# Group norm, frequency-derived value mask, residual and flow-guided sampling projection

A Trainium2 kernel in raw Bass, and a series of changes to it. Each change is traced through the code, then its result is given.

A first block normalises the input, quantises it for the frequency analysis and projects the values into `v`. The second block walks 18 chunks of 512 columns: the tensor engine synthesises `parts` into PSUM banks 0 to 3, the scalar engine squares and roots them, and the vector engine adds the squares and takes maxima of the `queries` in banks 4 and 5. Four steps later `spread` puts a mask into PSUM, `product` multiplies it into `v`, gpsimd adds the result to `xs`, and `turn` and `leave` transpose the sum into stage buffers that sync stores to `table`. A final stage normalises again, gathers rows of `table` and projects them. Each engine runs its own ordered stream, and counting semaphores such as `s2_ready`, `x1_ready` and `stage_ready` order the streams against each other.

## The inputs

The reference program's inputs, by name, type and shape:

~~~text
x: float32 [1, 256, 96, 96]
L0_conv_Wq: float32 [256, 256]
L0_conv_bq: float32 [256]
L0_conv_Wk: float32 [256, 256]
L0_conv_bk: float32 [256]
L0_conv_Wv: float32 [256, 256]
L0_conv_bv: float32 [256]
L1_conv_Wc: float32 [256, 256]
L1_conv_bc: float32 [256]
L1_conv_Woff: float32 [4, 2, 256]
L1_conv_boff: float32 [4, 2]
L1_conv_Wwt: float32 [4, 256]
L1_conv_bwt: float32 [4]
~~~

## The kernel

This version passes the check below. Parts that the changes do not touch are left out, as marked.

~~~python
import itertools
from contextlib import ExitStack
import numpy as np
import concourse.bass as bass
from concourse import mybir
F32 = mybir.dt.float32
BF16 = mybir.dt.bfloat16
F32R = mybir.dt.float32r
U32 = mybir.dt.uint32
ALU = mybir.AluOpType
ACT = mybir.ActivationFunctionType
AX_X = mybir.AxisListType.X
ds = bass.ds
P = 128
C, H, W = 256, 96, 96
HW = H * W
CB = C // P
NT = HW // P
GROUPS = 32
PER_GROUP = C // GROUPS
EPS = 1e-5
HEADS = 4
NFLOW = 3 * HEADS
NPROJ = C + NFLOW
LEVELS = 255.0
ROUND = 1.5 * 2.0 ** 23
CHUNK = 512
NCH = HW // CHUNK
QCH = 768
NQ = HW // QCH
QT = QCH // P
CUT = int(0.05 * (H // 2))
SPLITS = 3
ROWS = 32
STACK = SPLITS * ROWS
BLOCKS = 8
THIRD = HW // 3
THIRD_TILES = THIRD // P
def bf16_bits(a):
    u = np.ascontiguousarray(a, np.float32).view(np.uint32).astype(np.uint64)
    return ((u + 0x7FFF + ((u >> 16) & 1)) >> 16).astype(np.uint16)
def from_bits(b):
    return (b.astype(np.uint32) << 16).view(np.float32)
# ... lines 44 to 49 left out
def high_bits(a):
    u = a.astype(np.float32).view(np.uint32).astype(np.uint64)
    return (((u + 0x7FF + ((u >> 12) & 1)) >> 12) << 12).astype(np.uint32).view(np.float32)
# ... lines 53 to 58 left out
    def phase(ab):
        return 2 * np.pi * ((ab[0] * yy + ab[1] * xx) % W) / W
# ... lines 61 to 96 left out
def build(nc, x, WqT, bq, WvT, bv, WpT, bp, out):
# ... lines 98 to 101 left out
    table = nc.dram_tensor("table", (HW + W, 2 * C), F32, kind="Internal").ap()
    with ExitStack() as ctx:
        def sb(name, shape, dt=F32):
            return ctx.enter_context(nc.sbuf_tensor(name, shape, dt))
        def sem(name):
            return ctx.enter_context(nc.semaphore(name))
        ps = ctx.enter_context(nc.psum_tensor("ps", [P, 8, CHUNK], F32))
# ... lines 109 to 116 left out
        def link(eng, ins):
            linked[0] += 1
            ins.then_inc(link_sem, 1)
            eng.wait_ge(link_sem, linked[0])
        col = {}
        def column(name, n=1):
            if name not in col:
                col[name] = (sum(w for _, w in col.values()), n)
            a, w = col[name]
            return small[:, a:a + w]
# ... lines 127 to 131 left out
        column("one", 1)
        column("eye3", 3)
        with ExitStack() as c0:
            def sb0(name, shape, dt=F32):
                return c0.enter_context(nc.sbuf_tensor(name, shape, dt))
            v = sb0("v", [P, CB, HW])
            pick = sb0("pick", [P, 3, C], BF16)
            mask = sb0("mask", [P, CHUNK], BF16)
            wq = sb0("wq", [P, CB, C])
            wvs = sb0("wvs", [P, CB, C])
            bqs = sb0("bqs", [P, C], BF16)
            ones = sb0("ones", [P, P], BF16)
            with ExitStack() as c1:
                def sb1(name, shape, dt=F32):
                    return c1.enter_context(nc.sbuf_tensor(name, shape, dt))
# ... lines 147 to 158 left out
                PIECES = 6
# ... lines 160 to 186 left out
                v_free = sem("v_free")
                cst_ready = sem("cst_ready")
                def q_psum(slot):
                    return ps[:, 2 * slot:2 * slot + 2, :].rearrange("p b n -> p (b n)")[:, 0:QCH]
                PRE_CHUNKS = NQ
                PRE = CB * PRE_CHUNKS
                FOURS = NQ // 4
                assert NCH - PRE_CHUNKS == CB * FOURS
                with nc.Block(no_gpsimd_drain=True) as block:
                    @block.sync
                    def _(sp):
                        n = HW // PIECES
                        for t in range(CB):
                            for i in range(PIECES):
                                sp.dma_start(xs[:, t, i * n:(i + 1) * n], x_c[t][:, i * n:(i + 1) * n]) \
                                    .then_inc(x_landed[t][i], 16)
                                if t == 0 and i == 0:
                                    sp.dma_start(group[:, :], k_["group"]).then_inc(c_landed, 16)
                                    sp.dma_start(ident[:, :], k_["ident"]).then_inc(c_landed, 16)
                        sp.dma_start(wv[:, :, :], WvT.rearrange("(t p) n -> p t n", p=P)).then_inc(w_landed, 16)
                        sp.dma_start(column("bvp"), bv).then_inc(w_landed, 16)
                        sp.dma_start(ana[:, :, :], k_["ana"].bitcast(BF16)).then_inc(ana_landed, 16)
                        sp.dma_start(identb[:, :], k_["identb"].bitcast(BF16)).then_inc(bq_landed, 16)
                        sp.dma_start(wq[:, :, :], WqT.rearrange("(t p) n -> p t n", p=P)).then_inc(bq_landed, 16)
                        sp.dma_start(wp[:, :, :], WpT.rearrange("(t p) n -> p t n", p=P)).then_inc(bq_landed, 16)
                        sp.dma_start(pick[:, :, :], k_["pick"].bitcast(BF16)).then_inc(bq_landed, 16)
                        for r in range(3):
                            sp.dma_start(bq3[r:r + 1, :], bq.rearrange("(a n) -> a n", a=1)).then_inc(bq_landed, 16)
                        sp.dma_start(column("eye3")[0:3, :], k_["ident"][0:3, 0:3]).then_inc(bq_landed, 16)
                        sp.wait_ge(bq_landed, 16 * 8)
                        sp.wait_ge(ana_landed, 16)
                    @block.vector
                    def _(dve):
                        V = nc.vector
                        V.memset(column("one"), 1.0).then_inc(cst_ready, 1)
                        V.memset(ones[:, :], 1.0).then_inc(cst_ready, 1)
                        V.memset(bqs[:, :], 0.0).then_inc(cst_ready, 1)
                        V.memset(mask[:, :], 0.0).then_inc(cst_ready, 1)
                        per = NCH // PIECES
                        for t in range(CB):
                            for i in range(PIECES):
                                dve.wait_ge(x_landed[t][i], 16)
                                for j in range(i * per, (i + 1) * per):
                                    V.bn_stats(stats[:, t, j, :], xs[:, t, j * CHUNK:(j + 1) * CHUNK]).then_inc(stats_done, 1)
                        dve.wait_ge(stats_done, NCH * CB)
                        for t in range(CB):
# ... lines 233 to 275 left out
                        def rounded(n, u):
                            dve.wait_ge(abs_free, n + (CB * NQ + 1))
                            dve.wait_ge(transposed, n + 1)
                            V.tensor_scalar(u_ring[u][:, :], t_ring[u][:, :], -0.5 + 2.0 ** -16, ROUND,
                                            ALU.add, ALU.add).then_inc(u_ready, 1)
                        def q_out(n, u):
                            dve.wait_ge(transposed, n + 3)
                            dve.wait_ge(qt_free, n + 1)
                            V.tensor_scalar(qt_ring[u][:, :, :].rearrange("p a b -> p (a b)"), q_psum(u), -ROUND, None,
                                            ALU.add).then_inc(qt_ready, 1)
# ... lines 286 to 294 left out
                    def _(pool):
                        G = nc.gpsimd
                        done = [0]
                        def chain(ins):
                            done[0] += 1
                            ins.then_inc(bias_step, 1)
                            pool.wait_ge(bias_step, done[0])
                        pool.wait_ge(bq_landed, 16 * 8)
                        pool.wait_ge(cst_ready, 4)
                        chain(G.tensor_copy(bqp[0], bq3[:, :]))
                        chain(G.tensor_tensor(bq_rest, bq3[:, :], bqp[0], ALU.subtract))
                        chain(G.tensor_copy(bqp[1], bq_rest))
                        chain(G.tensor_tensor(bq_rest, bq_rest, bqp[1], ALU.subtract))
                        chain(G.tensor_copy(bqp[2], bq_rest))
                        for i in range(3):
                            o = bq_row if i else bq_sum
                            chain(G.tensor_scalar(o, bqp[i], column("eye3")[0:3, i:i + 1], 0.0, ALU.mult, ALU.add))
                            if i:
                                chain(G.tensor_tensor(bq_sum if i == 1 else bqs[0:3, :], bq_sum, bq_row, ALU.add))
                        for t in range(CB):
                            chain(G.tensor_scalar(wp[:, t, C:C + 2 * HEADS], wp[:, t, C:C + 2 * HEADS], W / (W - 1.0), 0.0, ALU.mult, ALU.add))
                        for t in range(CB):
                            pool.wait_ge(scale_ready, t + 1)
                            with pool.Fori(0, NQ // 2) as j:
                                for u in range(2):
                                    n = j * 2 + (t * NQ + u)
                                    pool.wait_ge(abs_ready, n + (CB * NQ + 1))
                                    pool.wait_ge(u_ready, n + 1)
                                    pool.sem_inc(a_seen, 1)
                                    nc.gpsimd.tensor_scalar(t_ring[u][:, :], a_ring[u][:, :], column("less_mn")[:, t:t + 1],
                                                            column("sc")[:, t:t + 1], ALU.add, ALU.mult).then_inc(abs_free, 1)
                    @block.scalar
                    def _(act):
                        S = nc.scalar
                        act.wait_ge(std_in, 1)
                        S.activation(column("std"), column("var"), ACT.Sqrt).then_inc(std_out, 1)
                        def absolute(t, j, u):
                            S.activation(a_ring[u][:, :], xs[:, t, ds(j * (2 * QCH) + u * QCH, QCH)], ACT.Abs,
                                         scale=column("rstd")[:, t:t + 1], bias=column("nmr")[:, t:t + 1]).then_inc(abs_ready, 1)
                        def v_out(n, chunk, ob, slot):
                            act.wait_ge(v_psum, n + 1)
                            S.activation(v[:, ob, ds(chunk * CHUNK, CHUNK)], ps[:, 4 + slot, :], ACT.Identity,
                                         bias=column("bvp")[:, ob:ob + 1]).then_inc(v_free, 1)
                        half = NQ // 2
                        act.wait_ge(norm_ready, 1)
                        absolute(0, 0, 0)
                        absolute(0, 0, 1)
                        act.wait_ge(bvp_ready, 1)
                        for t in range(CB):
                            with act.Fori(0, half - 1) as j:
                                for u in range(2):
                                    n = j * 2 + (t * NQ + u)
                                    act.wait_ge(abs_free, n + 1)
                                    absolute(t, j + 1, u)
                                    v_out(n, j + t * half, u, u)
                            for u in range(2):
                                n = (t + 1) * NQ - 2 + u
                                act.wait_ge(abs_free, n + 1)
                                absolute((t + 1) % CB, 0, u)
                                v_out(n, n // 2, u, u)
                        def two_steps(t, pair):
                            nxt = (t, pair + 1) if pair + 1 < half else (t + 1, 0)
                            for u in range(2):
                                act.wait_ge(abs_free, t * NQ + 2 * pair + u + CB * NQ + 1)
                                absolute(nxt[0], nxt[1], u)
                        for i in range(CB * FOURS):
                            t, j = i // FOURS, i % FOURS
                            two_steps(t, 2 * j)
                            if i > 0:
                                v_out(PRE + i - 1, PRE_CHUNKS + i - 1, 0, 0)
                            if i < CB * FOURS - 1:
                                two_steps(t, 2 * j + 1)
                        v_out(PRE + CB * FOURS - 1, NCH - 1, 0, 0)
                    @block.tensor
                    def _(pe):
                        T = nc.tensor
                        pe.wait_ge(c_landed, 32)
                        pe.wait_ge(mean_in, CB)
                        T.matmul(ps[:, 7, 0:2], group[:, :], column("mv").rearrange("p (t k) -> p k t", k=2)[:, 0, :],
                                 start=True, stop=True).then_inc(mean_out, 1)
                        pe.wait_ge(var_in, 1)
                        T.matmul(ps[:, 7, 2:4], group[:, :], column("e"), start=True, stop=True).then_inc(var_out, 1)
                        pe.wait_ge(norm_ready, 1)
                        pe.wait_ge(w_landed, 32)
# ... lines 379 to 387 left out
                        def v_unit(n, chunk, ob):
                            pe.wait_ge(v_free, n + 1)
                            for kb in range(CB):
                                m = T.matmul(ps[:, 4 + ob, :], wvs[:, kb, ob * P:(ob + 1) * P],
                                             xs[:, kb, ds(chunk * CHUNK, CHUNK)], start=kb == 0, stop=kb == CB - 1)
                            m.then_inc(v_psum, 1)
# ... lines 394 to 396 left out
                        pe.wait_ge(ana_landed, 16)
                        def turn(n, u):
                            pe.wait_ge(u_ready, n + 3)
                            for i in range(QT):
                                m = T.transpose(q_psum(u)[:, i * P:(i + 1) * P], u_ring[u][:, i * P:(i + 1) * P], ident[:, :])
                            m.then_inc(transposed, 1)
# ... lines 403 to 423 left out
                        def coef_psum(t):
                            return ps[:, 6, t * P:(t + 1) * P]
                        def nothing(t, start):
                            T.matmul(coef_psum(t), mask[:, 0:P], mask[:, 0:P], start=start, stop=not start, skip_group_check=True)
                        pe.wait_ge(cst_ready, 4)
                        turn(0, 0)
                        for t in range(CB):
# ... lines 431 to 436 left out
            with ExitStack() as c3:
                SLOTS = 3
                stage_all = sb0("stage", [P, SLOTS, 4 * C])
                stage = [[stage_all[:, i, h * 2 * C:(h + 1) * 2 * C].rearrange("p (a c) -> p a c", a=2) for h in range(2)]
                         for i in range(SLOTS)]
                stats = sb0("stats1", [P, CB, NCH, 6])
                ones_row = sb0("ones_row", [P, P])
                bias_row = sb0("bias_row", [1, NPROJ])
                grid = sb0("grid", [P, NT, NFLOW])
                zeros = sb0("zeros", [W, C])[:, :]
                ROUNDS = NCH // 3
                TPC = CHUNK // P
                LAG = 4
                def chunk_of(n):
                    return n % 3 * ROUNDS + n // 3
                def columns(n):
                    return slice(chunk_of(n) * CHUNK, (chunk_of(n) + 1) * CHUNK)
                with ExitStack() as c2:
                    def sb2(name, shape, dt=F32):
                        return c2.enter_context(nc.sbuf_tensor(name, shape, dt))
                    sel = sb2("sel", [STACK, 2, STACK])
                    stack = sb2("stack", [STACK, 2, C], F32R)
                    syn_ring = [sb2(f"syn_ring{i}", [STACK, CHUNK], F32R) for i in range(2)]
                    sq_ring = [sb2(f"sq_ring{i}", [P, 2, CHUNK]) for i in range(2)]
                    s2_ring = [[sb2(f"s2_ring{i}{c}", [P, CHUNK]) for c in range(CB)] for i in range(2)]
                    row_max = [sb2(f"row_max{i}", [P, 3, TPC, BLOCKS]) for i in range(2)]
                    m_f = sb2("m_f", [P, TPC, BLOCKS])
                    m_r = sb2("m_r", [P, TPC, BLOCKS])
                    m_p = sb2("m_p", [P, TPC, SPLITS, BLOCKS], BF16)
                coef = sq_ring[1][0:STACK, 1, 0:C]
                sel_landed = sem("sel_landed")
                syn_landed = [sem(f"syn_landed{i}") for i in range(2)]
                coef_ready = sem("coef_ready")
                summed = sem("summed")
                stack_ready = sem("stack_ready")
                late_v_psum = sem("late_v_psum")
                late_v_out = sem("late_v_out")
                parts_ready = sem("parts_ready")
                sq_ready = sem("sq_ready")
                s2_ready = sem("s2_ready")
                root_ready = sem("root_ready")
                q_ready = sem("q_ready")
# ... lines 479 to 484 left out
                y_ready = sem("y_ready")
                x1_ready = sem("x1_ready")
                stats1_done = sem("stats1_done")
                x1_turned = sem("x1_turned")
# ... lines 489 to 492 left out
                EARLY_V = [(12, 5), (13, 7)]
                STEP_V = [(14, 6), (15, 7), (16, 6), (17, 7)]
                LATE_V = EARLY_V + STEP_V
                def late_v_of(n):
                    return max(0, chunk_of(n) - LATE_V[0][0] + 1)
                def spread_banks(n):
                    return (6, 7) if n < NCH - 3 else ((0, 1), (2, 3), (4, 5))[n - (NCH - 3)]
                def sb3(name, shape, dt=F32):
                    return c3.enter_context(nc.sbuf_tensor(name, shape, dt))
                QUAD = 4 * C
                FLOWS = slice(C, C + 2 * HEADS)
                HEADS_COLS = slice(C, NPROJ)
                SKIP = float(2 ** 20)
                PAIRS = NT // 2
                DEPTH = 5
                ON_DVE = [[(k, q) for k in range(HEADS) for q in range(n[k])] for n in ((3, 3, 2, 2), (3, 2, 2, 2))]
                ON_PE = [[(k, q) for k in range(HEADS) for q in range(4) if (k, q) not in mine] for mine in ON_DVE]
                ND = [len(mine) for mine in ON_DVE]
                NP = [len(mine) for mine in ON_PE]
                HALF = 5
                TURNS = []
# ... lines 514 to 518 left out
                PLACE = {a: i for i, a in enumerate(itertools.chain(*TURNS))}
                SIZES = [2, 4, 6] + [12] * 5
                MOST = max(SIZES)
                FIRST = [sum(SIZES[:g]) for g in range(len(SIZES))]
                assert sum(SIZES) == NT
                GROUP_OF = [g for g, n in enumerate(SIZES) for _ in range(n)]
                UP_FRONT = 3
                FLOWS_AHEAD = 20
# ... lines 527 to 544 left out
                DIAGS = 4
# ... lines 546 to 587 left out
                PE_SUM, DVE_SUM, TURNED, PROJECT = (0, 1), 2, (3, 4), (5, 6)
                def flow_bank(g):
                    return (1, 4, 5)[g] if g < UP_FRONT else 7
                def added_by(t, n):
                    return PLACE[t, n] + 1
                def last_of_head(t, k):
                    return max(n for n, (head, _) in enumerate(ON_DVE[t % 2]) if head == k)
                def landings(t):
                    return 16 * (t // DEPTH + 1)
                def diags_by(t):
                    return (t // 2) * sum(NP) + sum(NP[:t % 2 + 1])
                with nc.Block(no_gpsimd_drain=True) as block:
                    @block.sync
                    def _(sp):
                        sp.dma_start(sel[:, :, :], k_["sel"]).then_inc(sel_landed, 16)
                        sp.dma_start(bias_row[:, :], bp.rearrange("(a n) -> a n", a=1)).then_inc(grid_landed, 16)
                        sp.dma_start(grid[:, :, :], k_["grid"]).then_inc(grid_landed, 16)
                        sp.wait_ge(zeros_ready, 1)
                        sp.dma_start(table[0:W, 0:C], zeros).then_inc(edges_stored, 16)
                        sp.dma_start(table[HW:HW + W, C:2 * C], zeros).then_inc(edges_stored, 16)
                        def store(n):
                            u = n % SLOTS
                            for h in range(2):
                                sp.wait_ge(stage_ready, 2 * n + h + 1)
                                r = chunk_of(n) * CHUNK + h * 2 * P
                                sp.dma_start(table[r + W:r + W + 2 * P, 0:C].rearrange("(a p) c -> p a c", p=P),
                                             stage[u][h]).then_inc(stored[u], 16)
                                sp.dma_start(table[r:r + 2 * P, C:2 * C].rearrange("(a p) c -> p a c", p=P),
                                             stage[u][h]).then_inc(stored[u], 16)
                        for n in range(NCH):
                            store(n)
                        for p in range(PAIRS):
                            sp.wait_ge(out_ready, p + 1)
                            sp.dma_start(out_c[:, :, p * 2 * P:(p + 1) * 2 * P], xs[:, :, p * 2 * P:(p + 1) * 2 * P]) \
                                .then_inc(written, 16)
                        sp.wait_ge(written, 16 * PAIRS)
                    @block.gpsimd
                    def _(pool):
                        def synthesis(n):
                            nc.gpsimd.dma_start(syn_ring[n % 2][:, :], k_["syn"][:, columns(n)]).then_inc(syn_landed[n % 2], 16)
                        synthesis(0)
                        synthesis(1)
                        nc.gpsimd.memset(zeros, 0.0).then_inc(zeros_ready, 1)
                        pool.wait_ge(grid_landed, 32)
                        nc.gpsimd.tensor_scalar(bias_row[:, FLOWS], bias_row[:, FLOWS], W / (W - 1.0), 0.0, ALU.mult, ALU.add) \
                            .then_inc(bias_row_ready, 1)
                        for n in range(NCH + LAG):
                            if n + 2 < NCH:
                                pool.wait_ge(parts_ready, 2 * n + 2)
                                synthesis(n + 2)
                            if n < LAG:
                                continue
                            pool.wait_ge(y_ready, n - LAG + 1)
                            here = columns(n - LAG)
                            nc.gpsimd.tensor_tensor(xs[:, :, here], xs[:, :, here], v[:, :, here], ALU.add).then_inc(x1_ready, 1)
                        nc.gpsimd.memset(more[:, :, :], 0.0).then_inc(more_filled, 1)
                        for u in range(len(stored)):
                            pool.wait_ge(stored[u], 64 * (NCH // len(stored)))
                        pool.wait_ge(edges_stored, 32)
                        pool.wait_ge(more_filled, 1)
                        for t in range(NT):
                            u = t % DEPTH
                            if t in FIRST:
                                pool.wait_ge(index_ready, GROUP_OF[t] + 1)
                            for k in range(HEADS):
                                if t >= DEPTH:
                                    pool.wait_ge(added, added_by(t - DEPTH, last_of_head(t - DEPTH, k)))
                                nc.gpsimd.indirect_dma_start(quad[u][k], None, table,
                                                             bass.IndirectOffsetOnAxis(ap=index[:, t, k:k + 1], axis=0),
                                                             bounds_check=HW + W - 1, oob_is_err=False) \
                                    .then_inc(landed[u][k], 16)
                    @block.vector
                    def _(dve):
                        V = nc.vector
                        V.tensor_copy(coef, ps[0:STACK, 6, 0:CB * P]).then_inc(coef_ready, 1)
                        dve.wait_ge(summed, 1)
                        both = ps[0:STACK, 4, :].rearrange("p (a n) -> p a n", a=2)
                        link(dve, V.tensor_copy(stack[:, :, :], both))
                        r = slice(2 * ROWS, STACK)
                        V.tensor_tensor(stack[r, :, :], both[r, :, :], stack[r, :, :].bitcast(F32), ALU.subtract) \
                            .then_inc(stack_ready, 1)
                        def square_sums(n):
                            for cb in range(CB):
                                dve.wait_ge(sq_ready, 2 * n + cb + 1)
                                if n >= 2:
                                    dve.wait_ge(q_ready, 2 * (n - 2) + 2)
                                V.tensor_tensor(s2_ring[n % 2][cb][:, :], sq_ring[cb][:, 0, :], sq_ring[cb][:, 1, :],
                                                ALU.add).then_inc(s2_ready, 1)
                        def maxima(n, h):
                            dve.wait_ge(q_ready, 2 * n + h + 1)
                            if n >= 6:
                                dve.wait_ge(m_folded, 4 * (n // 3 - 1))
                            V.tensor_reduce(row_max[n // 3 % 2][:, n % 3, 2 * h:2 * h + 2, :],
                                            ps[:, 4 + h, :].rearrange("p (t g r) -> p t r g", t=2, r=BLOCKS), AX_X, ALU.max) \
                                .then_inc(max_done, 1)
# ... lines 683 to 700 left out
                        def product(n):
                            dve.wait_ge(mask_psum, n + 1)
                            if late_v_of(n):
                                dve.wait_ge(late_v_out, late_v_of(n))
                            a = spread_banks(n)[0]
                            V.scalar_tensor_tensor(v[:, :, columns(n)], ps[:, a:a + 2, :], 1.0, v[:, :, columns(n)],
                                                   ALU.add, ALU.mult).then_inc(y_ready, 1)
                        def stat(n):
                            dve.wait_ge(x1_ready, n + 1)
                            for cb in range(CB):
                                V.bn_stats(stats[:, cb, n, :], xs[:, cb, columns(n)]).then_inc(stats1_done, 1)
                        square_sums(0)
                        for n in range(NCH):
                            if n >= 1:
                                maxima(n - 1, 1)
                            if n >= 3 and n % 3 == 0:
                                fold(n // 3 - 1)
                            if n >= LAG:
                                product(n - LAG)
                            if n + 1 < NCH:
                                square_sums(n + 1)
                            maxima(n, 0)
                            if n >= LAG + 1:
                                stat(n - LAG - 1)
                        maxima(NCH - 1, 1)
                        fold(ROUNDS - 1)
                        for n in range(NCH - LAG, NCH):
                            product(n)
                            stat(n - 1)
# ... lines 730 to 759 left out
                        def pairs_of(a, i):
                            return a.rearrange("p t (k c) -> p t k c", c=2)[:, :, :, i]
# ... lines 762 to 866 left out
                    def _(act):
                        S = nc.scalar
                        def v_out(i):
                            chunk, bank = LATE_V[i]
                            act.wait_ge(late_v_psum, i + 1)
                            S.activation(v[:, 1, chunk * CHUNK:(chunk + 1) * CHUNK], ps[:, bank, :], ACT.Identity,
                                         bias=column("bvp")[:, 1:2]).then_inc(late_v_out, 1)
                        def square(n, cb):
                            act.wait_ge(parts_ready, 2 * n + cb + 1)
                            if n >= 1:
                                act.wait_ge(s2_ready, 2 * (n - 1) + cb + 1)
                            S.activation(sq_ring[cb][:, :, :], ps[:, 2 * cb:2 * cb + 2, :], ACT.Square,
                                         scale=1.0 / HW).then_inc(sq_ready, 1)
                        def root(n, cb):
                            act.wait_ge(s2_ready, 2 * n + cb + 1)
                            S.activation(s2_ring[n % 2][cb][:, :], s2_ring[n % 2][cb][:, :], ACT.Sqrt).then_inc(root_ready, 1)
                        def mask_out(r):
                            act.wait_ge(m_turned, r + 1)
                            S.copy(mask[0:SPLITS * BLOCKS, :], ps[0:SPLITS * BLOCKS, 5, 0:CHUNK // 2].bitcast(BF16)) \
                                .then_inc(mask_ready, 1)
                        def leave(n, h):
                            act.wait_ge(x1_turned, 2 * n + h + 1)
                            if h == 0 and n >= SLOTS:
                                act.wait_ge(stored[n % SLOTS], 64 * (n // SLOTS))
                            S.copy(stage[n % SLOTS][h].rearrange("p a c -> p (a c)"), ps[:, 6 + h, :]).then_inc(stage_ready, 1)
# ... lines 892 to 897 left out
                        for n in range(NCH):
# ... lines 899 to 903 left out
                            for h in range(2):
                                if n + 1 < NCH:
                                    root(n + 1, h)
                                if n >= LAG + 1:
                                    leave(n - LAG - 1, h)
                            if n < len(STEP_V):
                                v_out(len(EARLY_V) + n)
                        for h in range(2):
                            leave(NCH - LAG - 1, h)
                        mask_out(ROUNDS - 1)
                        for n in range(NCH - LAG, NCH):
                            for h in range(2):
                                leave(n, h)
                        act.wait_ge(std1_in, 1)
                        S.activation(column("mean1"), column("var1"), ACT.Sqrt).then_inc(std1_out, 1)
                        def tents(g):
                            r = slice(0, SIZES[g])
# ... lines 921 to 927 left out
                            act.wait_ge(dist_ready, 2 * g + 2)
                            S.activation(tent[:, :, r, :], tent[:, :, r, :], ACT.Relu, scale=-1.0, bias=column("one")) \
                                .then_inc(tent_ready, 1)
                        def diags(t):
# ... lines 932 to 935 left out
                            for n, (k, q) in enumerate(ON_PE[t % 2]):
                                S.activation(diag[t % DIAGS][n], ident[:, :], ACT.Copy, scale=weights[:, t, k, q:q + 1]) \
                                    .then_inc(diag_ready, 1)
                        def diag_sums(t):
                            if t >= DIAGS:
                                act.wait_ge(projected, (t - DIAGS) // 2 + 1)
                            S.activation(diag_sum[t % DIAGS], ident[:, :], ACT.Copy, scale=wsum[:, t:t + 1]).then_inc(sum_ready, 1)
                        def keep(p):
                            act.wait_ge(turned, p + 1)
# ... lines 945 to 965 left out
                    def _(pe):
                        T = nc.tensor
                        def v_unit(i):
                            chunk, bank = LATE_V[i]
                            if i >= 2:
                                pe.wait_ge(late_v_out, i - 1)
                            for kb in range(CB):
                                m = T.matmul(ps[:, bank, :], wvs[:, kb, P:2 * P], xs[:, kb, chunk * CHUNK:(chunk + 1) * CHUNK],
                                             start=kb == 0, stop=kb == CB - 1)
                            m.then_inc(late_v_psum, 1)
                        def parts(n):
                            pe.wait_ge(syn_landed[n % 2], 16 * (n // 2 + 1))
                            for cb in range(CB):
                                if n >= 1:
                                    pe.wait_ge(sq_ready, 2 * (n - 1) + cb + 1)
                                for i in range(2):
                                    m = T.matmul(ps[:, 2 * cb + i, :], stack[:, i, cb * P:(cb + 1) * P], syn_ring[n % 2][:, :],
                                                 start=True, stop=True)
                                m.then_inc(parts_ready, 1)
                        def queries(n, h):
                            pe.wait_ge(root_ready, 2 * n + 2)
                            if n >= 1:
                                pe.wait_ge(max_done, 2 * (n - 1) + h + 1)
                            for i in range(2 * h, 2 * h + 2):
                                o = ps[:, 4 + h, (i % 2) * C:(i % 2 + 1) * C]
                                T.matmul(o, ones[:, :], bqs[:, :], start=True, stop=False)
                                for kb in range(CB):
                                    m = T.matmul(o, s2_ring[n % 2][kb][:, i * P:(i + 1) * P], wq[:, kb, :], start=False,
                                                 stop=kb == CB - 1)
                            m.then_inc(q_ready, 1)
                        def mask_turn(r):
                            pe.wait_ge(m_ready, r + 1)
                            o = ps[0:SPLITS * BLOCKS, 5, 0:CHUNK // 2].bitcast(BF16)
                            for i in range(TPC):
                                m = T.transpose(o[:, i * P:(i + 1) * P], m_p[:, i, :, :].rearrange("p s b -> p (s b)"), identb[:, :])
                            m.then_inc(m_turned, 1)
                        def spread(n):
                            pe.wait_ge(mask_ready, n // 3 + 1)
                            if 2 <= n < NCH - 3:
                                pe.wait_ge(stage_ready, 2 * (n - 2) + 2)
                            elif n == 1:
                                pe.wait_ge(y_ready, 1)
                            elif n == 0:
                                pe.wait_ge(late_v_out, len(LATE_V))
                            for cb in range(CB):
                                m = T.matmul(ps[:, spread_banks(n)[cb], :], pick[:, n % 3, cb * P:(cb + 1) * P], mask[:, :],
                                             start=True, stop=True)
                            m.then_inc(mask_psum, 1)
                        def turn(n):
                            pe.wait_ge(x1_ready, n + 1)
                            if n + 1 < NCH - 3:
                                pe.wait_ge(y_ready, n + 2)
                            for h in range(2):
                                if n >= NCH - 4:
                                    pe.wait_ge(stage_ready, 2 * (n - 1) + h + 1)
                                for a in range(2):
                                    for cb in range(CB):
                                        at = chunk_of(n) * CHUNK + (2 * h + a) * P
                                        m = T.transpose(ps[:, 6 + h, a * C + cb * P:a * C + (cb + 1) * P],
                                                        xs[:, cb, at:at + P], ident[:, :])
                                m.then_inc(x1_turned, 1)
                        v_unit(0)
                        pe.wait_ge(sel_landed, 16)
                        pe.wait_ge(coef_ready, 1)
                        for i in range(2):
                            m = T.matmul(ps[0:STACK, 4, i * C:(i + 1) * C], sel[:, i, :], coef, start=True, stop=True)
                        m.then_inc(summed, 1)
                        v_unit(1)
                        pe.wait_ge(stack_ready, 1)
                        parts(0)
                        pe.wait_ge(late_v_out, 1)
                        for n in range(NCH):
                            if n + 1 < NCH:
                                parts(n + 1)
                            if n >= LAG:
                                spread(n - LAG)
                            elif n < len(STEP_V):
                                v_unit(len(EARLY_V) + n)
                            queries(n, 0)
                            if n >= 3 and n % 3 == 0:
                                mask_turn(n // 3 - 1)
                            if n >= LAG + 1:
                                turn(n - LAG - 1)
                            if n >= 3 and n % 3 == 0:
                                pe.wait_ge(mask_ready, n // 3)
                            queries(n, 1)
                        spread(NCH - LAG)
                        turn(NCH - LAG - 1)
                        mask_turn(ROUNDS - 1)
                        turn(NCH - LAG)
                        for n in range(NCH - LAG + 1, NCH):
                            spread(n)
                        for n in range(NCH - LAG + 1, NCH):
                            turn(n)
                        pe.wait_ge(mean1_in, CB)
                        T.matmul(ps[:, 0, 0:2], group[:, :], column("mv").rearrange("p (t k) -> p k t", k=2)[:, 0, :],
                                 start=True, stop=True).then_inc(mean1_out, 1)
                        pe.wait_ge(var1_in, 1)
                        T.matmul(ps[:, 0, 2:4], group[:, :], column("e"), start=True, stop=True).then_inc(var1_out, 1)
                        def flows(t):
                            g = GROUP_OF[t]
                            i = t - FIRST[g]
                            if i == 0 and g >= UP_FRONT:
                                if g == UP_FRONT:
                                    pe.wait_ge(stage_ready, 2 * NCH)
                                else:
                                    pe.wait_ge(flow_taken, g)
                            for kb in range(CB):
                                m = T.matmul(ps[:, flow_bank(g), i * NFLOW:(i + 1) * NFLOW], xs[:, kb, t * P:(t + 1) * P],
                                             wps[:, kb, C:NPROJ], start=kb == 0, stop=kb == CB - 1)
                            m.then_inc(flow_psum, 1)
                        pe.wait_ge(wps_ready, CB)
                        pe.wait_ge(x1_ready, NCH)
                        for t in range(SIZES[0]):
                            flows(t)
                        def broadcast_bias(cols, bank):
                            o = ps[:, bank, cols]
                            for kb in range(CB):
                                T.matmul(o, nmr_wide[:, kb, :], wp[:, kb, cols], start=kb == 0, stop=False)
                            T.matmul(o, ones_row[0:1, :], bias_row[:, cols], start=False, stop=True).then_inc(bias_out, 1)
                        pe.wait_ge(wide_ready, 1 + CB)
                        pe.wait_ge(bias_row_ready, 1)
# ... lines 1088 to 1139 left out
def kernel(**inputs):
# ... lines 1141 to 1153 left out
    for name, a in laid.items():
        a = np.ascontiguousarray(a)
        arrays[f"in_{name}_dram"] = a
        args.append(nc.dram_tensor(f"in_{name}_dram", a.shape, _mybir.dt.from_np(a.dtype), kind="ExternalInput").ap())
    args.append(nc.dram_tensor("out_0_dram", (1, C, H, W), _mybir.dt.from_np(np.dtype("float32")),
# ... lines 1159 to 1163 left out
~~~

## The check

Each version is built for the chip and then run in the instruction-level simulator with its race detector on. The run must end, and the outputs must be finite and agree with the reference within bounds. A version can fail by a data race (a PSUM bank conflict among them), a semaphore race, a deadlock, NaN or inf, wrong values, a read of memory that it has not written, or a refusal by the build. The simulator fills memory that was never written with NaN and refuses most reads of bytes that still belong to an earlier tile.

## Change 1, to the kernel above

~~~diff
--- before.py
+++ after.py
@@ -457,13 +457,13 @@
                     sel = sb2("sel", [STACK, 2, STACK])
                     stack = sb2("stack", [STACK, 2, C], F32R)
                     syn_ring = [sb2(f"syn_ring{i}", [STACK, CHUNK], F32R) for i in range(2)]
-                    sq_ring = [sb2(f"sq_ring{i}", [P, 2, CHUNK]) for i in range(2)]
+                    sq_ring = [sb2(f"sq_ring{i}", [P, CHUNK]) for i in range(2)]
+                    coef = sb2("coef", [STACK, C])
                     s2_ring = [[sb2(f"s2_ring{i}{c}", [P, CHUNK]) for c in range(CB)] for i in range(2)]
                     row_max = [sb2(f"row_max{i}", [P, 3, TPC, BLOCKS]) for i in range(2)]
                     m_f = sb2("m_f", [P, TPC, BLOCKS])
                     m_r = sb2("m_r", [P, TPC, BLOCKS])
                     m_p = sb2("m_p", [P, TPC, SPLITS, BLOCKS], BF16)
-                coef = sq_ring[1][0:STACK, 1, 0:C]
                 sel_landed = sem("sel_landed")
                 syn_landed = [sem(f"syn_landed{i}") for i in range(2)]
                 coef_ready = sem("coef_ready")
@@ -639,7 +639,9 @@
                                 continue
                             pool.wait_ge(y_ready, n - LAG + 1)
                             here = columns(n - LAG)
-                            nc.gpsimd.tensor_tensor(xs[:, :, here], xs[:, :, here], v[:, :, here], ALU.add).then_inc(x1_ready, 1)
+                            for cb in range(CB):
+                                nc.gpsimd.tensor_tensor(xs[:, cb, here], xs[:, cb, here], v[:, cb, here], ALU.add) \
+                                    .then_inc(x1_ready, 1)
                         nc.gpsimd.memset(more[:, :, :], 0.0).then_inc(more_filled, 1)
                         for u in range(len(stored)):
                             pool.wait_ge(stored[u], 64 * (NCH // len(stored)))
@@ -659,7 +661,7 @@
                     @block.vector
                     def _(dve):
                         V = nc.vector
-                        V.tensor_copy(coef, ps[0:STACK, 6, 0:CB * P]).then_inc(coef_ready, 1)
+                        V.tensor_copy(coef[:, :], ps[0:STACK, 6, 0:CB * P]).then_inc(coef_ready, 1)
                         dve.wait_ge(summed, 1)
                         both = ps[0:STACK, 4, :].rearrange("p (a n) -> p a n", a=2)
                         link(dve, V.tensor_copy(stack[:, :, :], both))
@@ -671,7 +673,7 @@
                                 dve.wait_ge(sq_ready, 2 * n + cb + 1)
                                 if n >= 2:
                                     dve.wait_ge(q_ready, 2 * (n - 2) + 2)
-                                V.tensor_tensor(s2_ring[n % 2][cb][:, :], sq_ring[cb][:, 0, :], sq_ring[cb][:, 1, :],
+                                V.tensor_tensor(s2_ring[n % 2][cb][:, :], sq_ring[cb][:, :], ps[:, 2 * cb + 1, :],
                                                 ALU.add).then_inc(s2_ready, 1)
                         def maxima(n, h):
                             dve.wait_ge(q_ready, 2 * n + h + 1)
@@ -706,8 +708,8 @@
                             V.scalar_tensor_tensor(v[:, :, columns(n)], ps[:, a:a + 2, :], 1.0, v[:, :, columns(n)],
                                                    ALU.add, ALU.mult).then_inc(y_ready, 1)
                         def stat(n):
-                            dve.wait_ge(x1_ready, n + 1)
                             for cb in range(CB):
+                                dve.wait_ge(x1_ready, 2 * n + cb + 1)
                                 V.bn_stats(stats[:, cb, n, :], xs[:, cb, columns(n)]).then_inc(stats1_done, 1)
                         square_sums(0)
                         for n in range(NCH):
@@ -875,8 +877,9 @@
                             act.wait_ge(parts_ready, 2 * n + cb + 1)
                             if n >= 1:
                                 act.wait_ge(s2_ready, 2 * (n - 1) + cb + 1)
-                            S.activation(sq_ring[cb][:, :, :], ps[:, 2 * cb:2 * cb + 2, :], ACT.Square,
-                                         scale=1.0 / HW).then_inc(sq_ready, 1)
+                            S.activation(sq_ring[cb][:, :], ps[:, 2 * cb, :], ACT.Square, scale=1.0 / HW)
+                            S.activation(ps[:, 2 * cb + 1, :], ps[:, 2 * cb + 1, :], ACT.Square, scale=1.0 / HW) \
+                                .then_inc(sq_ready, 1)
                         def root(n, cb):
                             act.wait_ge(s2_ready, 2 * n + cb + 1)
                             S.activation(s2_ring[n % 2][cb][:, :], s2_ring[n % 2][cb][:, :], ACT.Sqrt).then_inc(root_ready, 1)
@@ -908,10 +911,8 @@
                                     leave(n - LAG - 1, h)
                             if n < len(STEP_V):
                                 v_out(len(EARLY_V) + n)
-                        for h in range(2):
-                            leave(NCH - LAG - 1, h)
                         mask_out(ROUNDS - 1)
-                        for n in range(NCH - LAG, NCH):
+                        for n in range(NCH - LAG - 1, NCH):
                             for h in range(2):
                                 leave(n, h)
                         act.wait_ge(std1_in, 1)
@@ -977,7 +978,7 @@
                             pe.wait_ge(syn_landed[n % 2], 16 * (n // 2 + 1))
                             for cb in range(CB):
                                 if n >= 1:
-                                    pe.wait_ge(sq_ready, 2 * (n - 1) + cb + 1)
+                                    pe.wait_ge(s2_ready, 2 * (n - 1) + cb + 1)
                                 for i in range(2):
                                     m = T.matmul(ps[:, 2 * cb + i, :], stack[:, i, cb * P:(cb + 1) * P], syn_ring[n % 2][:, :],
                                                  start=True, stop=True)
@@ -1012,7 +1013,7 @@
                                              start=True, stop=True)
                             m.then_inc(mask_psum, 1)
                         def turn(n):
-                            pe.wait_ge(x1_ready, n + 1)
+                            pe.wait_ge(x1_ready, 2 * n + 2)
                             if n + 1 < NCH - 3:
                                 pe.wait_ge(y_ready, n + 2)
                             for h in range(2):
@@ -1028,7 +1029,7 @@
                         pe.wait_ge(sel_landed, 16)
                         pe.wait_ge(coef_ready, 1)
                         for i in range(2):
-                            m = T.matmul(ps[0:STACK, 4, i * C:(i + 1) * C], sel[:, i, :], coef, start=True, stop=True)
+                            m = T.matmul(ps[0:STACK, 4, i * C:(i + 1) * C], sel[:, i, :], coef[:, :], start=True, stop=True)
                         m.then_inc(summed, 1)
                         v_unit(1)
                         pe.wait_ge(stack_ready, 1)
~~~

The change halves `sq_ring`, squares the odd `parts` banks in place in PSUM, gives `coef` its own buffer, splits the `x1_ready` increments per channel block and moves `leave(NCH - LAG - 1, h)` behind `mask_out(ROUNDS - 1)`. Two things are to be checked: whether `parts` overwrites a bank only after `square_sums` has read it, and whether every `x1_ready` wait, including `NCH` before `flows`, still covers its reads.

`parts(n)` waits for `s2_ready` at `2 * (n - 1) + cb + 1` before it writes banks `2 * cb` and `2 * cb + 1`. That increment rides on the add in `square_sums(n - 1)` that reads `sq_ring[cb]` and the odd bank. The add waits for `sq_ready`, carried by the second `ACT.Square`; the first stands ahead of it, and the Trainium skill's PSUM page calls the scalar queue strict FIFO, so the even bank is read too. On the vector engine `square_sums(n - 1)` stands behind `maxima(n - 3, 1)` and `product(n - 6)`, whose `queries` and `spread` precede `parts(n)`, so the wait closes no circle.

gpsimd now raises `x1_ready` twice per step, 36 in all, block 0 first. `stat` waits for `2 * n + cb + 1`, `turn` for `2 * n + 2`. The wait for `NCH`, 18, covers half, but the tensor engine passes `turn(17)`, which waits for 36, before `flows`.

`mask_out(5)` needs `mask_turn(5)`, issued before `turn(14)`, the first `turn` that needs `leave(13, h)`. The moved `leave` blocks nothing.

Verdict: it passes the check.

Result: the version passed the check.

## Change 2, on top of change 1

~~~diff
--- before.py
+++ after.py
@@ -1051,12 +1051,10 @@
                                 pe.wait_ge(mask_ready, n // 3)
                             queries(n, 1)
                         spread(NCH - LAG)
-                        turn(NCH - LAG - 1)
                         mask_turn(ROUNDS - 1)
-                        turn(NCH - LAG)
                         for n in range(NCH - LAG + 1, NCH):
                             spread(n)
-                        for n in range(NCH - LAG + 1, NCH):
+                        for n in range(NCH - LAG - 1, NCH):
                             turn(n)
                         pe.wait_ge(mean1_in, CB)
                         T.matmul(ps[:, 0, 0:2], group[:, :], column("mv").rearrange("p (t k) -> p k t", k=2)[:, 0, :],
@@ -1076,7 +1074,7 @@
                                              wps[:, kb, C:NPROJ], start=kb == 0, stop=kb == CB - 1)
                             m.then_inc(flow_psum, 1)
                         pe.wait_ge(wps_ready, CB)
-                        pe.wait_ge(x1_ready, NCH)
+                        pe.wait_ge(x1_ready, 2 * NCH)
                         for t in range(SIZES[0]):
                             flows(t)
                         def broadcast_bias(cols, bank):
~~~

The change issues the last five `turn` calls after all `spread` and `mask_turn` calls, and raises the `x1_ready` wait before `flows` to `2 * NCH`. Two things are to be checked: whether the scalar engine reaches `mask_out(ROUNDS - 1)` without needing a `turn` now issued after `spread(NCH - LAG + 1)`, and whether `spread` into banks 0 to 5 follows the last reads of their earlier contents.

After its loop the scalar engine issues `mask_out(ROUNDS - 1)` and only then `leave(13, h)` to `leave(17, h)`. The last `leave` inside the loop is `leave(12, h)`, at `n` 17, and `turn(12)` is issued in the tensor engine's own pass 17. `mask_out(5)` waits for `m_turned` 6 from `mask_turn(5)`, which now follows `spread(14)` directly. None of `turn(13)` to `turn(17)` is needed to raise `mask_ready` to 6, so `spread(15)` proceeds.

`spread(15)`, `spread(16)` and `spread(17)` write banks 0 to 5. Before them the tensor engine has passed `queries(17, 1)`, which waits for `root_ready` 36; each `root` waits for `s2_ready`, so `square_sums(17)` has read the squares of banks 0 to 3. For banks 4 and 5, `fold(ROUNDS - 1)` follows `maxima(17, 1)`, `mask_turn(5)` waits for `m_ready` 6, and `mask_ready` 6 rides on the copy that empties bank 5.

In banks 6 and 7, `turn(13)` waits for `y_ready` 15, so `product(14)` has read `spread(14)`. The 36 `x1_ready` increments meet `2 * NCH`.

Verdict: it passes the check.

Result: the version passed the check.

## Change 3, on top of change 2

~~~diff
--- before.py
+++ after.py
@@ -911,8 +911,10 @@
                                     leave(n - LAG - 1, h)
                             if n < len(STEP_V):
                                 v_out(len(EARLY_V) + n)
+                        for h in range(2):
+                            leave(NCH - LAG - 1, h)
                         mask_out(ROUNDS - 1)
-                        for n in range(NCH - LAG - 1, NCH):
+                        for n in range(NCH - LAG, NCH):
                             for h in range(2):
                                 leave(n, h)
                         act.wait_ge(std1_in, 1)
~~~

The change makes the scalar engine issue both halves of `leave(NCH - LAG - 1, h)` before `mask_out(ROUNDS - 1)` rather than after it. Two things are to be checked: whether `x1_turned` can reach the count for `leave(NCH - LAG - 1, h)` before `mask_out(ROUNDS - 1)` raises `mask_ready`, and whether the remaining `leave` calls still match the order of the `turn` calls and `stage_ready` waits.

Each `turn` raises `x1_turned` twice. The tensor engine's loop issues `turn(0)` to `turn(12)`, which gives 26. `leave(13, 0)` waits for 27, and only `turn(13)` can supply it. In the version this change starts from, `turn(13)` stands behind `spread(14)`, `mask_turn(5)` and `spread(15)` to `spread(17)`.

`spread(15)` waits for `mask_ready` at `15 // 3 + 1`, which is 6. The sixth `mask_out` is `mask_out(ROUNDS - 1)`, and it now stands behind `leave(13, 0)` and `leave(13, 1)` on the scalar engine. The scalar engine waits for `turn(13)`, the tensor engine cannot pass `spread(15)` to reach it, and `spread(15)` waits for the scalar engine. Behind this circle `product(15)` waits for `mask_psum` 16, the gpsimd add of step 15 for `y_ready` 16, and `store(13)` for `stage_ready` 27.

The remaining calls run `leave(14, h)` to `leave(17, h)`, in the order of `turn(14)` to `turn(17)`. Each of these turns waits for `stage_ready` `2 * (n - 1) + h + 1`, from the preceding `leave`. That order agrees, but it is never reached: the kernel deadlocks.

Verdict: it deadlocks.

Result: the version deadlocked.

~~~text
DeadlockException: Deadlock detected!
simulate(): machine quiescent with 30 timeline(s) still parked — deadlock:
  core 0 I-1383: parked on SemWait { wait: SyncWait { sync_type: semaphore, id: 164, ant_name: Some("stage_ready"), wait_mode: sem_ge_imm, wait_value: Some(27), wait_reg: None }, receive_overhead_ns: 0 }
  core 0 I-1570: parked on SemWait { wait: SyncWait { sync_type: semaphore, id: 160, ant_name: Some("y_ready"), wait_mode: sem_ge_imm, wait_value: Some(16), wait_reg: None }, receive_overhead_ns: 35 }
  core 0 I-1571: parked on DeviceAcquire { device: Engine { engine: Pool, component: WAIT_STAGE }, role: OTHER, parts: DeviceParts { mask: 65535, mode: 0 } }
  core 0 I-1573: parked on DeviceAcquire { device: Engine { engine: Pool, component: WAIT_STAGE }, role: OTHER, parts: DeviceParts { mask: 65535, mode: 0 } }
[cut]
~~~
